# A change to a kernel

A Trainium2 kernel in Tile. Each change is traced through the code before it is run; then its result is given, and at the end why.

## The inputs

From the reference program:

~~~python
kernel_name = 'mk_perceiver_d1_seqx_r4_4cc269'
~~~

The reference program's inputs, by name, type and shape:

~~~text
x: float32 [8, 64, 512]
ctx_2048: float32 [8, 1601, 512]
L0_xattn_ln_w: float32 [512]
L0_xattn_ln_b: float32 [512]
L0_xattn_wq: float32 [2048, 512]
L0_xattn_wq_scale: float32 []
L0_xattn_q_in_scale: float32 [512]
L0_xattn_wqx: float32 [2048, 512]
L0_xattn_wqx_scale: float32 []
L0_xattn_qx_in_scale: float32 [512]
L0_xattn_wk: float32 [1024, 512]
L0_xattn_wk_scale: float32 []
L0_xattn_k_in_scale: float32 [512]
L0_xattn_wv: float32 [1024, 512]
L0_xattn_wv_scale: float32 []
L0_xattn_v_in_scale: float32 [512]
L0_xattn_w_kv_x: float32 [2048, 512]
L0_xattn_qln_w: float32 [128]
L0_xattn_qln_b: float32 [128]
L0_xattn_kln_w: float32 [128]
L0_xattn_kln_b: float32 [128]
L0_xattn_qxln_w: float32 [128]
L0_xattn_qxln_b: float32 [128]
L0_xattn_kxln_w: float32 [128]
L0_xattn_kxln_b: float32 [128]
L0_xattn_wproj: float32 [512, 4096]
L0_xattn_proj_w_scale: float32 []
L0_xattn_proj_in_scale: float32 []
L0_xattn_proj_smooth: float32 [4096]
L0_attn_w_qkv: float32 [512, 8192]
L0_attn_w_z: float32 [512, 4096]
L0_attn_w_b: float32 [512, 32]
L0_attn_w_a: float32 [512, 32]
L0_attn_conv_w: float32 [8192, 4]
L0_attn_dt_bias: float32 [32]
L0_attn_a_log: float32 [32]
L0_attn_norm_w: float32 [128]
L0_attn_w_out: float32 [4096, 512]
L0_ffn_gate_w: float32 [8, 512]
L0_ffn_w1: float32 [8, 1024, 512]
L0_ffn_w2: float32 [8, 512, 1024]
L0_ffn_w3: float32 [8, 1024, 512]
~~~

## The kernel

This version passes the check below. Parts that the changes do not touch are left out, as marked.

~~~python
import math
from contextlib import ExitStack
import concourse.bass as bass
import concourse.tile as tile
from concourse import mybir
from concourse.masks import make_identity
F32 = mybir.dt.float32
F16 = mybir.dt.float16
BF = mybir.dt.bfloat16
U16 = mybir.dt.uint16
AF = mybir.ActivationFunctionType
ALU = mybir.AluOpType
AX = mybir.AxisListType
PSUM = bass.MemoryType.PSUM
DRAM = bass.MemoryType.DRAM
B, S, H, G, D, SC = 8, 64, 512, 8, 128, 1601
NTOK = B * S
TCH = [(t, min(128, SC - t)) for t in range(0, SC, 128)]
NT = len(TCH)
KBLK = [(0, 404), (404, 404), (808, 404), (1212, 389)]
SCP = NT * 128
ISQ = 1.0 / math.sqrt(D)
WS = 64.0
PSC = 1024.0
class Kern:
    CAP = 192
    def __init__(self, nc, tc, I, out, dbg=None):
        self.nc, self.tc, self.I, self.out, self.dbg = nc, tc, I, out, dbg or {}
        self.uid = 0
    def t(self, pool, shape, dt, tag, bufs=None):
        self.uid += 1
        kw = {} if bufs is None else {"bufs": bufs}
        return pool.tile(shape, dt, tag=tag, name=f"{tag}_{self.uid}", **kw)
    def dump(self, name, ap, where=None):
        if name in self.dbg:
            d = self.dbg[name]
            self.nc.sync.dma_start(d if where is None else d[where], ap)
    def rsqrt(self, pool, src, shape, tag):
        o = self.t(pool, shape, F32, tag)
        n = 1
        for s in shape[1:]:
            n *= s
        if len(shape) == 2:
            e = self.mhalf[: shape[0], :n]
        else:
            e = self.mhalf[: shape[0], :n].rearrange("p (a b) -> p a b", a=shape[1])
        self.nc.gpsimd.tensor_tensor(o, src, e, ALU.pow)
        return o
    def consts(self, pool):
        nc = self.nc
        self.ident = self.t(pool, [128, 128], F32, "ident")
        make_identity(nc, self.ident)
        self.mhalf = self.t(pool, [128, 64], F32, "mhalf")
        nc.gpsimd.memset(self.mhalf, -0.5)
        self.ones = self.t(pool, [128, 1], F16, "ones16")
        nc.gpsimd.memset(self.ones, 1.0)
    def col(self, pool, name, n, tag):
        t = self.t(pool, [128, n], F32, tag)
        self.nc.scalar.dma_start(t, self.I[name])
        return t
    def bc(self, pool, name, n, tag):
        t = self.t(pool, [128, n], F32, tag)
        self.nc.scalar.dma_start(t, self.I[name].broadcast_to([128, n]))
        return t
    def layer_stats(self, sp, x, n, eps, tag, bias_scale=1.0):
        nc = self.nc
        st = self.t(sp, [128, n, 6], F32, tag + "st")
        mv = self.t(sp, [128, n, 2], F32, tag + "mv")
        for c in range(n):
            nc.vector.bn_stats(st[:, c, :], x[:, c, :])
        for c in range(n):
            nc.vector.bn_aggr(mv[:, c, :], st[:, c, :])
        ve = self.t(sp, [128, n], F32, tag + "ve")
        nc.vector.tensor_scalar(ve, mv[:, :, 1], 1.0, eps, ALU.mult, ALU.add)
        rs = self.rsqrt(sp, ve, [128, n], tag + "rs")
        return mv, rs
    def normalize(self, out, x, mv, rs, n):
        for c in range(n):
            self.nc.vector.tensor_scalar(
                out[:, c, :], x[:, c, :], mv[:, c, 0:1], rs[:, c : c + 1], ALU.subtract, ALU.mult
            )
    def fp8(self, pool, y, out, shape, tag):
        nc = self.nc
        nc.vector.tensor_scalar(y, y, -448.0, None, ALU.max)
        e = self.t(pool, shape, BF, tag + "e", bufs=1)
        nc.vector.tensor_scalar(e.bitcast(U16), y.bitcast(U16), 0x7F80, None, ALU.bitwise_and)
        m = self.t(pool, shape, F32, tag + "m", bufs=1)
        nc.vector.tensor_scalar(m, e, 2.0**-6, 1.5 * 2.0**20, ALU.max, ALU.mult)
        s = self.t(pool, shape, F32, tag + "s", bufs=1)
        nc.vector.tensor_tensor(s, y, m, ALU.add)
        nc.gpsimd.tensor_tensor(out, s, m, ALU.subtract)
    def phase_x(self):
        nc, tc, I = self.nc, self.tc, self.I
        GP = 2
        f2 = lambda x: x.rearrange("p a b -> p (a b)")
        with ExitStack() as c:
            P = lambda n, b, **k: c.enter_context(tc.tile_pool(name=n, bufs=b, **k))
            one, sm, wk, cx = P("xone", 1), P("xsm", 3), P("xwk", 2), P("xcx", 2)
            pk, psc, po = P("xpk", 2, space=PSUM), P("xpsc", 2, space=PSUM), P("xpo", 2, space=PSUM)
            pv, px = P("xpv", 1, space=PSUM), P("xpx", 1, space=PSUM)
            names = ("qx", "q", "k", "v")
            lw, lb = self.col(one, "L0_xattn_ln_w", 4, "lw"), self.col(one, "L0_xattn_ln_b", 4, "lb")
            isc = {n: self.col(one, f"L0_xattn_{n}_in_scale", 4, "isc" + n) for n in names}
            wsc = {n: self.bc(one, f"L0_xattn_w{n}_scale", 1, "wsc" + n) for n in names}
            lnw = {n: self.col(one, f"L0_xattn_{n}ln_w", 1, "lnw" + n) for n in ("qx", "q", "k", "kx")}
            lnb = {n: self.col(one, f"L0_xattn_{n}ln_b", 1, "lnb" + n) for n in ("qx", "q", "k", "kx")}
            rsm = self.col(one, "L0_xattn_proj_smooth", 32, "rsm")
            nc.vector.reciprocal(rsm, rsm)
            nc.vector.tensor_scalar(rsm, rsm, 1.0 / (PSC * WS), None, ALU.mult)
            kw, kb = lnw["kx"], lnb["kx"]
            kb2 = [self.t(one, [128, 1], F16, f"kb{i}") for i in range(2)]
            nc.scalar.copy(kb2[0], kb)
            nc.vector.tensor_tensor(kb2[1], kb, kb2[0], ALU.subtract)
            def split_kv(j):
                for ic in range(4):
                    st = self.t(wk, [128, 8, 128], F32, "s")
                    nc.sync.dma_start(
                        f2(st), I["L0_xattn_w_kv_x"][ic * 128 : (ic + 1) * 128, j * 1024 : (j + 1) * 1024]
                    )
                    if j == 0:
                        m = self.t(sm, [128, 8], F32, "wm")
                        nc.vector.tensor_reduce(m, st, AX.X, ALU.add)
                        nc.vector.tensor_scalar(m, m, 1.0 / 128, None, ALU.mult)
                        nc.vector.tensor_tensor(st, st, m.unsqueeze(2).broadcast_to([128, 8, 128]), ALU.subtract)
                    hl = [self.t(wk, [128, 8, 128], F16, f"P{i}", bufs=1) for i in range(2)]
                    nc.scalar.activation(hl[0], st, AF.Copy, scale=WS)
                    nc.vector.scalar_tensor_tensor(out=hl[1], in0=st, scalar=WS, in1=hl[0], op0=ALU.mult, op1=ALU.subtract)
                    for i in range(2):
                        nc.sync.dma_start(self.kvD[j, :, :, i, ic, :].rearrange("g p d -> p g d"), hl[i])
            def load_kv(j, g):
                w = self.t(cx, [128, 2, 4, 128], F16, "wkx" if j == 0 else "wvx")
                nc.sync.dma_start(w, self.kvD[j, g])
                return w
            xc = [self.t(wk, [128, 2, 512], F32, f"pT{i}") for i in range(2)]
            for k in range(4):
                nc.sync.dma_start(xc[k // 2][:, k % 2, :], I["x"][k * 128 : (k + 1) * 128, :])
            for _ in range(2):
                for i in range(2):
                    mv, rs = self.layer_stats(sm, xc[i], 2, 1e-5, "la")
                    self.normalize(xc[i], xc[i], mv, rs, 2)
            hT = [self.t(wk, [128, 2, 512], F32, f"pT{i}") for i in range(2)]
            for ic in range(4):
                p = self.t(po, [128, 4, 128], F32, "po")
                for k in range(4):
                    nc.tensor.transpose(p[:, k, :], xc[k // 2][:, k % 2, ic * 128 : (ic + 1) * 128], self.ident)
                nc.scalar.activation(
                    hT[ic // 2][:, ic % 2, :], f2(p), AF.Identity, scale=lw[:, ic : ic + 1], bias=lb[:, ic : ic + 1]
                )
            def quantize(name):
                rsc = self.t(sm, [128, 4], F32, "rsc")
                nc.vector.reciprocal(rsc, isc[name])
                xq = self.t(one, [128, 4, 512], F16, "xq" + name)
                for ic in range(4):
                    for o in (slice(0, 256), slice(256, 512)):
                        y = self.t(wk, [128, 256], BF, "ybf", bufs=1)
                        nc.vector.tensor_scalar(
                            y, hT[ic // 2][:, ic % 2, o], rsc[:, ic : ic + 1], 448.0, ALU.mult, ALU.min
                        )
                        self.fp8(wk, y, xq[:, ic, o], [128, 256], "fo")
                return xq
            def norm_heads(p, name, n, q):
                st, mv = self.t(sm, [128, 4, 6], F32, "lst"), self.t(sm, [128, 4, 2], F32, "lmv")
                for a in range(n):
                    nc.vector.bn_stats(st[:, a, :], p[:, a, :])
                for a in range(n):
                    nc.vector.bn_aggr(mv[:, a, :], st[:, a, :])
                ve, nm = self.t(sm, [128, 4], F32, "lve"), self.t(sm, [128, 4], F32, "lnm")
                for a, w in ((slice(0, n), wsc[name]),) if name != "qk" else ((slice(0, 2), wsc["q"]), (slice(2, 3), wsc["k"])):
                    nc.vector.tensor_scalar(ve[:, a], mv[:, a, 1], w, w, ALU.mult, ALU.mult)
                nc.vector.tensor_scalar(ve[:, :n], ve[:, :n], 1e-5, None, ALU.add)
                rs = self.rsqrt(sm, ve[:, :n], [128, n], "lrs")
                for a, w in ((slice(0, n), wsc[name]),) if name != "qk" else ((slice(0, 2), wsc["q"]), (slice(2, 3), wsc["k"])):
                    nc.vector.tensor_scalar(rs[:, a], rs[:, a], w, None, ALU.mult)
                nc.vector.scalar_tensor_tensor(out=nm[:, :n], in0=mv[:, :n, 0], scalar=-1.0, in1=rs, op0=ALU.mult, op1=ALU.mult)
                for a in range(n):
                    nc.scalar.activation(q[:, a, :], p[:, a, :], AF.Identity, scale=rs[:, a : a + 1], bias=nm[:, a : a + 1])
            def parts(w, l, wst, s):
                nc.scalar.activation(w, wst, AF.Identity, scale=s)
                nc.vector.scalar_tensor_tensor(out=l, in0=wst, scalar=s, in1=w, op0=ALU.mult, op1=ALU.subtract)
            def queries(ob, xq):
                W = [self.t(wk, [128, 4, 512], F16, f"w{i}", bufs=1) for i in range(2)]
                for o in (slice(0, 256), slice(256, 512)):
                    wst = self.t(wk, [128, 4, 256], F32, "wst", bufs=1)
                    nc.sync.dma_start(
                        wst, I["L0_xattn_wqx"][:, ob * 512 + o.start : ob * 512 + o.stop].rearrange("(c p) o -> p c o", p=128)
                    )
                    for ic in range(4):
                        parts(W[0][:, ic, o], W[1][:, ic, o], wst[:, ic, :], isc["qx"][:, ic : ic + 1])
                for k in range(4):
                    p = self.t(psc, [128, 4, 128], F32, "psc")
                    for ic in range(4):
                        for j in range(2):
                            nc.tensor.matmul(
                                f2(p), xq[:, ic, k * 128 : (k + 1) * 128], W[j][:, ic, :],
                                start=(ic == 0 and j == 0), stop=(ic == 3 and j == 1),
                            )
                    q = self.t(wk, [128, 4, 128], F32, "pT1")
                    norm_heads(p, "qx", 4, q)
                    p2 = self.t(po, [128, 4, 128], F32, "po")
                    for a in range(4):
                        nc.tensor.transpose(p2[:, a, :], q[:, a, :], self.ident)
                    n32 = self.t(wk, [128, 2, 4, 64], F32, "oT0")
                    nc.scalar.activation(
                        n32, p2.rearrange("p a (b s) -> p b a s", b=2), AF.Identity, scale=lnw["qx"], bias=lnb["qx"]
                    )
                    st = [self.t(wk, [128, 2, 4, 64], F16, f"sqk{i}", bufs=1) for i in range(2)]
                    nc.scalar.copy(st[0], n32)
                    nc.gpsimd.tensor_tensor(st[1], n32, st[0], ALU.subtract)
                    for i in range(2):
                        nc.sync.dma_start(
                            self.qxD[2 * k : 2 * k + 2, i, :, ob * 4 : ob * 4 + 4, :].rearrange("b d h s -> d b h s"), st[i]
                        )
            xq, GW = {}, {}
            def group_weights(g):
                W = [self.t(wk, [128, 4, 512], F16, f"w{i}", bufs=1) for i in range(2)]
                for n, o, m in (("q", 0, 256), ("k", 256, 128), ("v", 384, 128)):
                    wst = self.t(wk, [128, 4, 256], F32, "wst", bufs=1)
                    nc.sync.dma_start(
                        wst[:, :, :m], I[f"L0_xattn_w{n}"][:, g * m : (g + 1) * m].rearrange("(c p) o -> p c o", p=128)
                    )
                    for ic in range(4):
                        parts(W[0][:, ic, o : o + m], W[1][:, ic, o : o + m], wst[:, ic, :m], isc[n][:, ic : ic + 1])
                GW[g] = W
# ... lines 224 to 228 left out
            def attend(g, k):
                W = GW[g]
                p = self.t(px, [128, 4, 128], F32, "px")
                for n, o, m in (("q", 0, 2), ("k", 2, 1), ("v", 3, 1)):
                    for ic in range(4):
                        for j in range(2):
                            nc.tensor.matmul(
                                f2(p[:, o : o + m, :]), xq[n][:, ic, k * 128 : (k + 1) * 128], W[j][:, ic, o * 128 : (o + m) * 128],
                                start=(ic == 0 and j == 0), stop=(ic == 3 and j == 1),
                            )
                v = [self.t(wk, [128, 128], F16, f"sv{i}", bufs=1) for i in range(2)]
                nc.scalar.activation(v[0], p[:, 3, :], AF.Identity, scale=vsc)
                nc.vector.scalar_tensor_tensor(out=v[1], in0=p[:, 3, :], scalar=vsc, in1=v[0], op0=ALU.mult, op1=ALU.subtract)
                q = self.t(wk, [128, 3, 128], F32, "sq32", bufs=1)
                norm_heads(p, "qk", 3, q)
                yield
                p = self.t(px, [128, 3, 128], F32, "px")
                for a in range(3):
                    nc.tensor.transpose(p[:, a, :], q[:, a, :], self.ident)
                n32 = self.t(wk, [128, 3, 128], F32, "sq32", bufs=1)
                nc.scalar.activation(n32[:, 0:2, :], p[:, 0:2, :], AF.Identity, scale=lnw["q"], bias=lnb["q"])
                nc.scalar.activation(n32[:, 2, :], p[:, 2, :], AF.Identity, scale=lnw["k"], bias=lnb["k"])
# ... lines 251 to 280 left out
                yield
            cT, cN, qx = {}, {}, {}
            def load(b):
                hs, ls = [], []
                for ic in range(4):
                    h, l = self.t(cx, [128, SC], F16, "cTh", bufs=5), self.t(cx, [128, SC], F16, "cTl", bufs=5)
                    for t0, tn in ((0, 401), (401, 400), (801, 400), (1201, 400)):
                        st = self.t(cx, [128, 512], F32, "cst")[:, :tn]
                        ts = slice(t0, t0 + tn)
                        nc.sync.dma_start(st, I["ctxT"][b, ic * 128 : (ic + 1) * 128, ts])
                        nc.scalar.copy(h[:, ts], st)
                        nc.gpsimd.tensor_tensor(l[:, ts], st, h[:, ts], ALU.subtract)
                    hs.append(h)
                    ls.append(l)
                cT[b] = (hs, ls)
            def load_n(b):
                hs, ls = [], []
                for t0, tn in TCH:
                    st = self.t(cx, [128, 512], F32, "cst")
                    nc.sync.dma_start(st[:tn], I["ctx"][b, t0 : t0 + tn, :])
                    h, l = self.t(cx, [128, 512], F16, "cNh", bufs=14), self.t(cx, [128, 512], F16, "cNl", bufs=14)
                    nc.scalar.copy(h[:tn], st[:tn])
                    nc.gpsimd.tensor_tensor(l[:tn], st[:tn], h[:tn], ALU.subtract)
                    hs.append(h)
                    ls.append(l)
                cN[b] = (hs, ls)
            def load_q(b):
                qx[b] = self.t(cx, [128, 2, 16, 64], F16, "qx", bufs=1)
                nc.sync.dma_start(qx[b], self.qxD[b].rearrange("i d h s -> d i h s"))
            st = {}
            def stage_k(n):
                b, g = divmod(n, G)
                kh, kl = self.t(wk, [128, SC], F16, "kh", bufs=3), self.t(wk, [128, SC], F16, "kl", bufs=3)
                sqh, sql = self.t(wk, [128, SCP], F16, "sqh", bufs=1), self.t(wk, [128, SCP], F16, "sql", bufs=1)
                nc.gpsimd.memset(sqh[:, SC:], 0.0)
                nc.gpsimd.memset(sql[:, SC:], 0.0)
                w = load_kv(0, g)
                for t0, tn in KBLK:
                    p = self.t(pk, [128, 512], F32, "pk")[:, :tn]
                    ts = slice(t0, t0 + tn)
                    for ic in range(4):
                        self.mm3(p, [w[:, i, ic, :] for i in range(2)], [z[ic][:, ts] for z in cT[b]], ic == 0, ic == 3)
                    nc.scalar.activation(kh[:, ts], p, AF.Identity, scale=kw)
                    sq = self.t(wk, [128, 404], F32, "sq")[:, :tn]
                    nc.scalar.activation(sq, p, AF.Square, scale=1.0 / 16)
                    nc.vector.scalar_tensor_tensor(
                        out=kl[:, ts], in0=p, scalar=kw, in1=kh[:, ts], op0=ALU.mult, op1=ALU.subtract
                    )
                    nc.gpsimd.tensor_scalar(sqh[:, ts], sq, 1.0, 0.0, ALU.mult, ALU.add)
                    nc.gpsimd.tensor_tensor(sql[:, ts], sq, sqh[:, ts], ALU.subtract)
                st[n] = dict(kh=kh, kl=kl, sqh=sqh, sql=sql)
            def stage_v(n):
# ... lines 333 to 335 left out
                for j in range(NT):
                    for i, q in enumerate((z["sqh"], z["sql"])):
                        nc.tensor.matmul(p[:, j : j + 1], q[:, j * 128 : j * 128 + 128], self.ones, start=i == 0, stop=i == 1)
                q2 = qx[b][:, :, 2 * g : 2 * g + 2, :].rearrange("p i h s -> p i (h s)")
                for i, (a, x) in enumerate(((0, 0), (0, 1), (1, 0))):
                    nc.tensor.matmul(p[:, 15:16], q2[:, a, :], kb2[x], start=i == 0, stop=i == 2)
# ... lines 342 to 346 left out
            def stage_b(n):
                z = st[n]
                p = self.t(pv, [NT, 128], F32, "pv")
                nc.tensor.transpose(p, z["r"], self.ident)
                rr = self.t(sm, [NT, 128], F32, "rr")
                nc.vector.tensor_copy(rr, p)
                nc.sync.dma_start(self.rsD[n].rearrange("o (j p) -> (o j) p", j=NT), rr)
                rb = self.t(wk, [128, SCP], F32, "rb", bufs=1)
                nc.sync.dma_start(rb, self.rsD[n].broadcast_to([128, SCP]))
                z["rb"] = rb
            def stage_s(n):
                b, g = divmod(n, G)
                z = st[n]
                q2 = qx[b][:, :, 2 * g : 2 * g + 2, :].rearrange("p i h s -> p i (h s)")
                s = self.t(wk, [128, SC], F32, "s")
                mx = self.t(sm, [128, 4], F32, "mx")
                for k, (t0, tn) in enumerate(KBLK):
                    p = self.t(psc, [128, 512], F32, "psc")[:, :tn]
                    ts = slice(t0, t0 + tn)
                    for i, (a, x) in enumerate(((0, "kh"), (0, "kl"), (1, "kh"))):
                        nc.tensor.matmul(p, q2[:, a, :], z[x][:, ts], start=i == 0, stop=i == 2)
                    nc.vector.tensor_tensor_reduce(
                        out=s[:, ts], in0=p, in1=z["rb"][:, ts], scale=1.0, scalar=-3e38, op0=ALU.mult, op1=ALU.max,
                        accum_out=mx[:, k : k + 1],
                    )
                m = self.t(sm, [128, 1], F32, "m")
                nc.vector.tensor_reduce(m, mx, AX.X, ALU.max)
                nc.vector.tensor_tensor(m, m, z["cq"], ALU.add)
                nb = self.t(sm, [128, 1], F32, "nb")
                nc.vector.tensor_scalar(nb, m, z["cq"], -ISQ, ALU.subtract, ALU.mult)
                su = self.t(sm, [128, 1], F32, "su")
                nc.scalar.activation(s, s, AF.Exp, bias=nb, scale=ISQ, accum_out=su)
                nc.vector.reciprocal(su, su)
                nc.vector.tensor_scalar(su, su, PSC, None, ALU.mult)
                P2 = [self.t(wk, [128, SCP], F16, f"P{i}", bufs=1) for i in range(2)]
                for x in P2:
                    nc.gpsimd.memset(x[:, SC:], 0.0)
                nc.vector.tensor_scalar(P2[0][:, :SC], s, su, None, ALU.mult)
                nc.vector.scalar_tensor_tensor(
                    out=P2[1][:, :SC], in0=s, scalar=su, in1=P2[0][:, :SC], op0=ALU.mult, op1=ALU.subtract
                )
                gi = n % GP
                if gi == 0:
                    pT[n // GP] = [self.t(wk, [128, NT, GP, 128], F16, f"pT{i}") for i in range(2)]
                for i in range(2):
                    nc.sync.dma_start_transpose(pT[n // GP][i][:, :, gi, :], P2[i])
                del st[n]
            pT = {}
            def stage_o(j):
                b, g0 = divmod(j * GP, G)
                d = pT.pop(j)
                oT = [self.t(wk, [128, 4, GP, 128], F16, f"oT{i}") for i in range(2)]
                w = [load_kv(1, g0 + gi) for gi in range(GP)]
                for ic in range(4):
                    p = self.t(po, [128, GP, 128], F32, "po")
                    cs = slice(ic * 128, ic * 128 + 128)
                    for k, (t0, tn) in enumerate(TCH):
                        self.mm3(p, [z[k][:tn, cs] for z in cN[b]], [z[:tn, k] for z in d], k == 0, k == NT - 1)
                    nc.scalar.copy(oT[0][:, ic], p)
                    nc.vector.tensor_tensor(oT[1][:, ic], p, oT[0][:, ic], ALU.subtract)
                p = self.t(po, [128, GP, 128], F32, "po")
                for gi in range(GP):
                    for ic in range(4):
                        self.mm3(p[:, gi, :], [w[gi][:, i, ic, :] for i in range(2)], [z[:, ic, gi, :] for z in oT], ic == 0, ic == 3)
                self.quant_out(wk, p, 2 * GP, rsm[:, 16 + 2 * g0 : 16 + 2 * g0 + 2 * GP], b, 16 + 2 * g0)
            split_kv(0)
            load(0)
            xqx = quantize("qx")
            for ob in range(4):
                queries(ob, xqx)
            split_kv(1)
            load_n(0)
            for m in ("q", "k", "v"):
                xq[m] = quantize(m)
            NN = B * G
            items = [(g, k) for g in range(G) for k in range(4)]
            todo = []
            for g, k in items:
                todo.append((g, k))
            gen = None
            nsteps, total = 0, 4 * len(items)
            for n in range(NN + 5):
                if n < NN:
                    stage_k(n)
                if n - 1 in range(0, NN, G):
                    load_q((n - 1) // G)
                if 0 <= n - 1 < NN:
                    stage_v(n - 1)
                if n % G == 2 and n // G + 1 < B:
                    load(n // G + 1)
                    load_n(n // G + 1)
                if 0 <= n - 2 < NN:
                    stage_s(n - 2)
                if n >= 4 and (n - 4) % GP == GP - 1:
                    stage_o((n - 4) // GP)
                if 0 <= n - 1 < NN:
                    stage_b(n - 1)
                while n >= 3 and nsteps < total and nsteps < (n - 2) * total / 56:
                    if gen is None:
                        g, k = todo.pop(0)
                        if k == 0:
                            group_weights(g)
                        gen = attend(g, k)
                    next(gen, None)
                    nsteps += 1
                    if nsteps % 4 == 0:
                        next(gen, None)
                        gen = None
    def quant_out(self, pool, po, nh, rsm, b, h0):
        nc = self.nc
        y32 = self.t(pool, [128, 4, 64], F32, "y32", bufs=1)
        pv = po.rearrange("p a (h s) -> p a h s", s=64)
        r = rsm.unsqueeze(1).broadcast_to([128, 2, 2]) if nh == 2 else rsm.rearrange("p (a h) -> p a h", a=2)
        nc.vector.tensor_tensor(
            y32.rearrange("p (a h) s -> p a h s", a=2), pv, r.unsqueeze(3).broadcast_to([128, 2, 2, 64]), ALU.mult
        )
        y = self.t(pool, [128, 4, 64], BF, "ybf", bufs=1)
        nc.vector.tensor_scalar(y, y32, 448.0, None, ALU.min)
        cq = self.t(pool, [128, 4, 64], F16, "cq")
        self.fp8(pool, y, cq, [128, 4, 64], "fo")
        if nh == 2:
            self.nc.sync.dma_start(self.cqD[:, b : b + 2, h0 : h0 + 2, :], cq.rearrange("p (b h) s -> p b h s", b=2))
        else:
            nc.sync.dma_start(self.cqD[:, b, h0 : h0 + nh, :], cq)
    def wblock(self, pool, src, scale, tag="wb", tagw=None, stb=1):
        nc = self.nc
        st = self.t(pool, [128, 4, 512], F32, tag + "s", bufs=stb)
        nc.sync.dma_start(st, src.rearrange("(c p) o -> p c o", p=128))
        tagw = tagw or tag
        h, l = self.t(pool, [128, 4, 512], F16, tagw + "h"), self.t(pool, [128, 4, 512], F16, tagw + "l")
        nc.scalar.activation(h, st, AF.Copy if isinstance(scale, float) else AF.Identity, scale=scale)
        nc.vector.scalar_tensor_tensor(out=l, in0=st, scalar=scale, in1=h, op0=ALU.mult, op1=ALU.subtract)
        return h, l
    def split(self, hi, lo, src, scale=1.0, eng=None):
        nc = self.nc
        if scale == 1.0:
            nc.scalar.copy(hi, src)
            (eng or nc.vector).tensor_tensor(lo, src, hi, ALU.subtract)
        else:
            nc.scalar.activation(hi, src, AF.Copy, scale=scale)
            (eng or nc.vector).scalar_tensor_tensor(out=lo, in0=src, scalar=scale, in1=hi, op0=ALU.mult, op1=ALU.subtract)
    def mm3(self, p, A, Bm, first=True, last=True):
        for n, (a, b) in enumerate(((0, 0), (0, 1), (1, 0))):
            self.nc.tensor.matmul(p, A[a], Bm[b], start=first and n == 0, stop=last and n == 2)
    def ln_T(self, sm, one, pt, x, tag, keep=None, htag=None):
        mv, rs = self.layer_stats(sm, x, 4, 1e-5, tag)
        h = self.t(one, [128, 4, 512], F32, htag or tag + "h", bufs=1)
        self.normalize(h, x, mv, rs, 4)
        hT = [self.t(keep or one, [128, 4, 512], F16, f"{tag}T{i}") for i in range(2)]
        for ic in range(4):
            p = self.t(pt, [128, 4, 128], F32, "pt")
            for k in range(4):
                self.nc.tensor.transpose(p[:, k, :], h[:, k, ic * 128 : (ic + 1) * 128], self.ident)
            self.split(hT[0][:, ic, :], hT[1][:, ic, :], p.rearrange("p a b -> p (a b)"))
        return hT
    def phase_proj(self, x1):
        nc, I = self.nc, self.I
        with ExitStack() as c:
            P = lambda n, b, **k: c.enter_context(self.tc.tile_pool(name=n, bufs=b, **k))
            one, w, ps = P("pjone", 1), P("pjw", 2), P("pjps", 4, space=PSUM)
            cq = self.t(one, [128, 32, 512], F16, "cqs")
            for b in range(B):
                (nc.sync if b % 2 else nc.scalar).dma_start(cq[:, :, b * 64 : (b + 1) * 64], self.cqD[:, b])
            x = self.t(one, [128, 4, 512], F32, "x")
            nc.scalar.dma_start(x, I["x"].rearrange("(k p) d -> p k d", p=128))
# ... lines 512 to 517 left out
            for blk in range(8):
                W = self.wblock(w, I["L0_xattn_wproj"][blk * 512 : (blk + 1) * 512, :], 1.0)
                for j in range(4):
                    hd = blk * 4 + j
                    for k in range(4):
                        for i in range(2):
                            nc.tensor.matmul(
                                acc[k], cq[:, hd, k * 128 : k * 128 + 128], W[i][:, j, :],
                                start=hd == 0 and i == 0, stop=hd == 31 and i == 1,
                            )
            for k in range(4):
# ... lines 529 to 532 left out
    def phase_g(self, x1):
        nc, tc, I = self.nc, self.tc, self.I
        CK, CQ, CV, CT = 256.0, 4096.0, 64.0, 64.0
        CM = CQ / CK
        CR = 16.0
        CO = 64.0
        f2 = lambda x: x.rearrange("p a b -> p (a b)")
        with ExitStack() as c:
            P = lambda n, b, **k: c.enter_context(tc.tile_pool(name=n, bufs=b, **k))
# ... lines 542 to 571 left out
            W0 = self.wblock(w, I["L0_attn_w_qkv"][:, 2048:2560], WS)
            hT = self.ln_T(sm, wk, pt, x1, "gl", one, htag="dc")
            wab = self.t(wk, [128, 4, 64], F32, "gz")
            nc.sync.dma_start(wab[:, :, 0:32], I["L0_attn_w_a"].rearrange("(c p) o -> p c o", p=128))
# ... lines 576 to 579 left out
            for k in range(4):
                for ic in range(4):
                    ks = slice(k * 128, k * 128 + 128)
                    self.mm3(pab[:, k, :], [h[:, ic, ks] for h in hT], [w[:, ic, :] for w in wab2], ic == 0, ic == 3)
            T4 = lambda pool, tag, b=None: self.t(pool, [128, 4, 32], F32, tag, b)
            bc4 = lambda x: x.unsqueeze(1).broadcast_to([128, 4, 32])
# ... lines 586 to 591 left out
            nc.vector.tensor_scalar(beta, th, 0.5, 0.5, ALU.mult, ALU.add)
            nc.vector.scalar_tensor_tensor(out=na, in0=a, scalar=-1.0, in1=a, op0=ALU.mult, op1=ALU.min)
            nc.scalar.activation(na, na, AF.Exp)
            nc.scalar.activation(na, na, AF.Ln, bias=1.0)
# ... lines 596 to 615 left out
            def chunk(W, j, ch):
                p = self.t(pl, [128, 8, 64], F32, "pl")
                js = slice(j * 128, j * 128 + 128)
                for ic in range(4):
                    self.mm3(p.rearrange("p b t -> p (b t)"), [x[:, ic, js] for x in W], [h[:, ic, :] for h in hT], ic == 0, ic == 3)
                ac = self.t(wk, [128, 8, 64], F32, "ac", bufs=3)
                nc.scalar.activation(ac, p, AF.Identity, scale=cw[:, ch, 3:4])
# ... lines 623 to 630 left out
            def a_kq(q):
                z = G4[q]
                z["kq"] = [self.t(wk, [128, 4, 2, 512], F16, f"kq{i}", bufs=1) for i in range(2)]
                for y, (kind, cs) in enumerate((("k", CK), ("q", CQ))):
                    W = W0
                    if q + y > 0:
                        W = self.wblock(w, I["L0_attn_w_qkv"][:, (4 - 4 * y + q) * 512 : (5 - 4 * y + q) * 512], WS)
# ... lines 638 to 651 left out
                    if kind == "k":
# ... lines 653 to 661 left out
                        nc.vector.tensor_scalar(z["sr"], z["sr"], CR / (CT * CM), None, ALU.mult)
                    else:
                        z["ef"] = self.t(sm, [128, 4, 4], F32, "ef")
                        nc.vector.tensor_scalar(z["ef"], ss, 1e-6 * D * (CR * CV / CO) ** 2, None, ALU.mult)
            def a_v(q):
                z = G4[q]
                z["vb"] = []
                for hb in range(2):
                    W = self.wblock(w, I["L0_attn_w_qkv"][:, (8 + 2 * q + hb) * 512 : (9 + 2 * q + hb) * 512], WS)
# ... lines 671 to 680 left out
            def a_z(q):
                for hb in range(2):
                    W = self.wblock(w, I["L0_attn_w_z"][:, (2 * q + hb) * 512 : (2 * q + hb + 1) * 512], WS)
                    for k in range(4):
                        p = self.t(pl, [128, 512], F32, "pl")
                        for ic in range(4):
                            self.mm3(p, [h[:, ic, k * 128 : k * 128 + 128] for h in hT], [x[:, ic, :] for x in W], ic == 0, ic == 3)
                        gz = self.t(wk, [128, 512], F32, "gz")
                        nc.scalar.activation(gz, p, AF.Silu, scale=1.0 / WS)
                        nc.sync.dma_start(self.gzD[k, :, (2 * q + hb) * 512 : (2 * q + hb + 1) * 512], gz)
                        yield
# ... lines 692 to 704 left out
            def decay2(q):
                z = G4[q]
                for k in range(4):
                    d = z["dc"][:, k]
                    nc.gpsimd.tensor_tensor(
                        d, d, z["br"][:, k].rearrange("p h v -> p (h v)").unsqueeze(2).broadcast_to([128, 8, 64]), ALU.mult
                    )
            def stage_b(q, k):
                z = G4[q]
                kq = z["kq"]
                p = self.t(pb, [128, 4, 2, 64], F32, "pb")
                for kh in range(4):
                    for b2 in range(2):
                        ts = slice((2 * k + b2) * 64, (2 * k + b2) * 64 + 64)
                        self.mm3(p[b2 * 64 : b2 * 64 + 64, kh], [x[:, kh, 0, ts] for x in kq], [x[:, kh, :, ts] for x in kq])
                d = z["dc"][:, k].rearrange("p (h v) i -> p h v i", v=2)
                S32, M32 = self.t(wk, [128, 8, 64], F32, "S32"), self.t(wk, [128, 8, 64], F32, "M32")
                for y, x in enumerate((S32, M32)):
                    nc.vector.tensor_tensor(
                        x.rearrange("p (h v) i -> p h v i", v=2), p[:, :, y, :].unsqueeze(2).broadcast_to([128, 4, 2, 64]), d, ALU.mult
                    )
                for b2 in range(2):
                    for x in range(2):
                        r0 = b2 * 64 + x * 32
                        n = k * 4 + b2 * 2 + x
                        nc.sync.dma_start(
                            self.sD[q, n * 8 : n * 8 + 8].rearrange("h a i -> a h i"), S32[r0 : r0 + 32, :, x * 32 : x * 32 + 32]
                        )
                S2 = z["S", k] = self.t(wk, [128, 2, 8, 64], F16, "S2", bufs=5)
                M2 = z["M", k] = self.t(wk, [128, 2, 8, 64], F16, "M2", bufs=5)
                self.split(S2[:, 0], S2[:, 1], S32, CT)
                self.split(M2[:, 0], M2[:, 1], M32, 1.0, nc.gpsimd)
                if q == 1 and k == 1:
                    self.dump("S32", S32)
                    self.dump("M32", M32)
            def stage_c(q):
                SM = self.t(wk, [128, 32, 32], F32, "SM", bufs=1)
                nc.sync.dma_start(SM, self.sD[q])
                eng = nc.gpsimd
                X = self.t(wk, [128, 32, 32], F32, "X", bufs=1)
# ... lines 745 to 763 left out
            def stage_d(q, k):
                z = G4[q]
                n = q * 4 + k
                T, R = Tt[n % 2], Rb[n % 2]
                S2, M2 = z["S", k], z["M", k]
                U = self.t(wk, [128, 2, 8, 32], F16, "U")
# ... lines 770 to 821 left out
                for hb in range(2):
                    p = self.t(*((pl, [128, 4, 128], F32, "pl") if q == 3 else (pm, [128, 4, 128], F32, "pm")))
                    po.append(p)
                    vb = z["vb"][hb]
# ... lines 826 to 858 left out
            def w_out(q):
                G4[q]["wo"] = [
                    self.wblock(w, I["L0_attn_w_out"][(2 * q + i) * 512 : (2 * q + i + 1) * 512, :], nw, "wb", tagw="wo")
                    for i in range(2)
                ]
            def weave(*seqs):
                seqs = [list(s) for s in seqs]
                pos = [0] * len(seqs)
                while True:
                    best = None
                    for i, s in enumerate(seqs):
# ... lines 870 to 877 left out
            def steps(gen, n):
                return [lambda: next(gen, None)] * n
            def pipe(q):
                gens = [stage_d(q, k) for k in range(4)]
                out = []
                lag = 1 if q == 3 else 2
                for s in range(5 + lag * 3):
                    for k in range(4):
                        if 0 <= s - lag * k < 5:
                            out.append(lambda g=gens[k]: next(g, None))
                return out
# ... lines 889 to 891 left out
            for q in range(5):
# ... lines 893 to 905 left out
                if q < 4:
                    weave(steps(a_v(q), 9), steps(a_kq(q + 1), 9) if q < 3 else [])
                if q < 3:
                    decay2(q + 1)
            self.dump("x2", x1)
    def phase_m(self, x2):
        nc, tc, I = self.nc, self.tc, self.I
        E, CAP, FAR = 8, self.CAP, 10000
        CT = [(t, min(128, CAP - t)) for t in range(0, CAP, 128)]
        with ExitStack() as c:
            P = lambda n, b, **k: c.enter_context(tc.tile_pool(name=n, bufs=b, **k))
            keep = P("mkeep", 1)
            ov = self.t(keep, [128, 4, 8], F32, "ov")
            cnt = self.t(keep, [1, 1], mybir.dt.int32, "cnt")
            hT = [self.t(keep, [128, 4, 512], F16, f"mlT{i}") for i in range(2)]
            with ExitStack() as c2:
                self.experts(c2, x2, keep, hT, ov, cnt, CAP, CT, FAR)
            for k in range(4):
                nc.sync.dma_start(self.out[k * 128 : (k + 1) * 128, :], x2[:, k, :])
            most = nc.values_load(cnt, min_val=0, max_val=NTOK)
            with tc.If(most > CAP):
                with ExitStack() as c2:
                    self.dense(c2, x2, hT, ov)
                for k in range(4):
                    nc.sync.dma_start(self.out[k * 128 : (k + 1) * 128, :], x2[:, k, :])
    def experts(self, c, x2, keep, hT, ov, cnt, CAP, CT, FAR):
        nc, tc, I = self.nc, self.tc, self.I
        E = 8
        f2 = lambda x: x.rearrange("p a b -> p (a b)")
        P = lambda n, b, **k: c.enter_context(tc.tile_pool(name=n, bufs=b, **k))
        one, sm, w, wk = P("mone", 1), P("msm", 2), P("mw", 3), P("mwk", 2)
        pa, py, pt = P("mpa", 2, space=PSUM), P("mpy", 2, space=PSUM), P("mpt", 2, space=PSUM)
        def weights(e):
            r = {}
            for n in ("w1", "w3"):
                r[n] = [self.wblock(w, I["L0_ffn_" + n][e, :, fb * 512 : (fb + 1) * 512], WS, "wb", n, 3) for fb in range(2)]
            r["w2"] = [self.wblock(w, I["L0_ffn_w2"][e, fb * 512 : (fb + 1) * 512, :], WS, "wb", "w2", 3) for fb in range(2)]
            return r
        W = {0: weights(0)}
# ... lines 945 to 950 left out
        for ic in range(4):
            p = self.t(pt, [128, 4, 128], F32, "pt")
            for k in range(4):
                nc.tensor.transpose(p[:, k, :], h[:, k, ic * 128 : (ic + 1) * 128], self.ident)
            self.split(hT[0][:, ic, :], hT[1][:, ic, :], f2(p))
        gw = self.t(one, [128, 4, 8], F32, "gw")
        nc.sync.dma_start(gw, I["L0_ffn_gate_w"].rearrange("(c p) e -> p c e", p=128))
# ... lines 958 to 971 left out
        for k in range(4):
            for ic in range(4):
                self.mm3(p[:, k, :], [x[:, ic, k * 128 : k * 128 + 128] for x in hT], [g[:, ic, :] for g in gw2], ic == 0, ic == 3)
        pr = self.t(one, [128, 4, 8], F32, "pr")
        t4 = lambda tag: self.t(one, [128, 4], F32, tag)
# ... lines 977 to 1009 left out
        for k in range(4):
            for j in range(k + 1):
                nc.tensor.matmul(pp[:, k, :], tri if j == k else on, ms[:, j, :], start=j == 0, stop=j == k)
        slot = self.t(one, [128, 4, 8], F32, "slot")
        nc.vector.scalar_tensor_tensor(out=slot, in0=ms, scalar=-float(FAR), in1=pp, op0=ALU.mult, op1=ALU.add)
# ... lines 1015 to 1021 left out
        OT = self.t(one, [128, E, 8, 128], F16, "OT")
        Y = [self.t(one, [128, E, len(CT), 512], F16, f"Y{i}") for i in range(2)]
        def gather(e):
            O = self.t(wk, [128, 4, 256], F16, "O")
# ... lines 1026 to 1048 left out
        for e in range(E):
# ... lines 1050 to 1052 left out
            for f in range(0, 8, 2):
# ... lines 1054 to 1063 left out
                self.split(hh[0][:, f : f + 2, :], hh[1][:, f : f + 2, :], s32, 1.0, nc.gpsimd)
                if f == 0 and e + 1 < E:
                    W[e + 1] = weights(e + 1)
                if f == 2 and e + 1 < E:
                    g = gather(e + 1)
            for j, (c0, cn) in enumerate(CT):
                p = self.t(py, [128, 512], F32, "py")
                for f in range(8):
                    self.mm3(p[:cn], [x[:, f, c0 : c0 + cn] for x in hh], [x[:, f % 4, :] for x in We["w2"][f // 4]], f == 0, f == 7)
                yh, yl = Y[0][:cn, e, j, :], Y[1][:cn, e, j, :]
                s = ws[:cn, j : j + 1]
                nc.scalar.activation(yh, p[:cn], AF.Identity, scale=s)
                nc.vector.scalar_tensor_tensor(out=yl, in0=p[:cn], scalar=s, in1=yh, op0=ALU.mult, op1=ALU.subtract)
        for k in range(4):
            p = self.t(py, [128, 512], F32, "py")
            n = 0
            for e in range(E):
                for j, (c0, cn) in enumerate(CT):
                    for i in range(2):
                        nc.tensor.matmul(
                            p, OT[:cn, e, 2 * k + j, :], Y[i][:cn, e, j, :], start=n == 0, stop=n == 2 * E * len(CT) - 1
                        )
                        n += 1
            nc.vector.scalar_tensor_tensor(out=x2[:, k, :], in0=p, scalar=1.0 / WS, in1=x2[:, k, :], op0=ALU.mult, op1=ALU.add)
    def dense(self, c, x2, hT, ov):
        nc, tc, I = self.nc, self.tc, self.I
        P = lambda n, b, **k: c.enter_context(tc.tile_pool(name=n, bufs=b, **k))
        w, wk = P("dw", 2), P("dwk", 2)
        pa, py = P("dpa", 2, space=PSUM), P("dpy", 2, space=PSUM)
        nc.vector.tensor_scalar(ov, ov, 1.0 / WS, None, ALU.mult)
        for e in range(8):
            hh = [self.t(wk, [128, 8, 512], F16, f"hh{i}") for i in range(2)]
            for fb in range(2):
                W1 = self.wblock(w, I["L0_ffn_w1"][e, :, fb * 512 : (fb + 1) * 512], WS, "wa")
                W3 = self.wblock(w, I["L0_ffn_w3"][e, :, fb * 512 : (fb + 1) * 512], WS, "wc")
                for j in range(4):
                    js = slice(j * 128, j * 128 + 128)
                    pp = []
                    for n, W in ((0, W1), (1, W3)):
                        p = self.t(pa, [128, 512], F32, f"pa{n}")
                        for ic in range(4):
                            self.mm3(p, [x[:, ic, js] for x in W], [h[:, ic, :] for h in hT], ic == 0, ic == 3)
                        pp.append(p)
                    s32 = self.t(wk, [128, 512], F32, "s32")
                    nc.scalar.activation(s32, pp[0], AF.Silu, scale=1.0 / WS)
                    nc.vector.tensor_tensor(s32, s32, pp[1], ALU.mult)
                    self.split(hh[0][:, fb * 4 + j, :], hh[1][:, fb * 4 + j, :], s32)
            W2 = [self.wblock(w, I["L0_ffn_w2"][e, fb * 512 : (fb + 1) * 512, :], WS, "wd") for fb in range(2)]
            for k in range(4):
                p = self.t(py, [128, 512], F32, "py")
                for f in range(8):
                    self.mm3(
                        p, [x[:, f, k * 128 : k * 128 + 128] for x in hh], [x[:, f % 4, :] for x in W2[f // 4]], f == 0, f == 7
                    )
                nc.vector.scalar_tensor_tensor(
                    out=x2[:, k, :], in0=p, scalar=ov[:, k, e : e + 1], in1=x2[:, k, :], op0=ALU.mult, op1=ALU.add
                )
def build(nc, tc, I, out, dbg=None, phases="x0 x1 pj gd mo"):
    k = Kern(nc, tc, I, out, dbg)
    with ExitStack() as c:
        top = c.enter_context(tc.tile_pool(name="const", bufs=1))
        dr = c.enter_context(tc.tile_pool(name="dram", bufs=1, space=DRAM))
        k.consts(top)
        k.qxD = k.t(dr, [8, 2, 128, 16, 64], F16, "qxD")
        k.cqD = k.t(dr, [128, 8, 32, 64], F16, "cqD")
        k.kvD = k.t(dr, [2, G, 128, 2, 4, 128], F16, "kvD")
        k.rsD = k.t(dr, [B * G, 1, SCP], F32, "rsD")
        k.grD = k.t(dr, [4, 2, 1, 4, 8, 64], F32, "grD")
        k.gzD = k.t(dr, [4, 128, 4096], F32, "gzD")
        k.sD = k.t(dr, [4, 128, 32, 32], F32, "sD")
        k.xD = k.t(dr, [4, 2, 16, 2, 8, 1024], F16, "xD")
        if "x1" in phases:
            k.phase_x()
        if "qxD" in k.dbg:
            nc.sync.dma_start(k.dbg["qxD"], k.qxD)
            nc.sync.dma_start(k.dbg["cqD"], k.cqD if "x1" in phases else k.cqD[:, :, :16, :])
        res = c.enter_context(tc.tile_pool(name="res", bufs=1))
        x1 = k.t(res, [128, 4, 512], F32, "x1")
        if "pj" in phases:
            k.phase_proj(x1)
        elif "x1in" in I:
            nc.sync.dma_start(x1, I["x1in"].rearrange("(k p) d -> p k d", p=128))
        if "gd" in phases:
            k.phase_g(x1)
        if "mo" in phases:
            k.phase_m(x1)
def layout(inp):
    import numpy as np
    a = {n: np.asarray(v) for n, v in inp.items()}
    r = {}
    r["x"] = a["x"].reshape(512, 512)
    r["ctx"] = a["ctx_2048"]
    r["ctxT"] = a["ctx_2048"].transpose(0, 2, 1)
    X = "L0_xattn_"
    for n in ("ln_w", "ln_b"):
        r[X + n] = a[X + n].reshape(4, 128).T
    for n in ("q", "qx", "k", "v"):
        r[f"{X}w{n}"] = a[f"{X}w{n}"].T
        r[f"{X}w{n}_scale"] = a[f"{X}w{n}_scale"].reshape(1, 1)
        r[f"{X}{n}_in_scale"] = a[f"{X}{n}_in_scale"].reshape(4, 128).T
    for n in ("q", "qx", "k", "kx"):
        for s in "wb":
            r[f"{X}{n}ln_{s}"] = a[f"{X}{n}ln_{s}"].reshape(128, 1)
    r[X + "w_kv_x"] = a[X + "w_kv_x"].T
    r[X + "wproj"] = a[X + "wproj"].T
    r[X + "proj_smooth"] = a[X + "proj_smooth"].reshape(32, 128).T
    for n in ("proj_w_scale", "proj_in_scale"):
        r[X + n] = a[X + n].reshape(1, 1)
    A = "L0_attn_"
    for n in ("w_qkv", "w_z", "w_b", "w_a", "w_out"):
        r[A + n] = a[A + n]
    r[A + "conv_w"] = a[A + "conv_w"].reshape(64, 128, 4).transpose(1, 0, 2)
    for n in ("dt_bias", "a_log"):
        r[A + n] = a[A + n].reshape(1, -1)
    r[A + "norm_w"] = a[A + "norm_w"].reshape(128, 1)
    r["L0_ffn_gate_w"] = a["L0_ffn_gate_w"].T
    for n in ("w1", "w2", "w3"):
        r["L0_ffn_" + n] = a["L0_ffn_" + n].transpose(0, 2, 1)
    return {n: np.ascontiguousarray(v) for n, v in r.items()}
def kernel(**inputs):
    import numpy as np
    import concourse.bacc as bacc
    from concourse.bass_utils import run_bass_kernel_spmd
    arrays = layout(inputs)
    nc = bacc.Bacc("TRN2", target_bir_lowering=False, num_devices=1)
    I = {
        n: nc.dram_tensor(f"in_{n}", a.shape, mybir.dt.from_np(a.dtype), kind="ExternalInput").ap()
        for n, a in arrays.items()
    }
    out = nc.dram_tensor("out", (NTOK, H), F32, kind="ExternalOutput").ap()
# ... lines 1194 to 1198 left out
~~~

## The check

Each version is built for the chip and then run in the instruction-level simulator with its race detector on. The run must end, and the outputs must be finite and agree with the reference within bounds. A version can fail by a data race, a semaphore race, a deadlock, NaN or inf, wrong values, a read of memory that it has not written, or a refusal by the build. The simulator fills memory that was never written with NaN and refuses most reads of bytes that still belong to an earlier tile. Tile gives a tile its slot at its first write; tiles of one tag take their slots in the order in which the code first writes them, while other ready work may be reordered; a deadlock over slots is found when the kernel is built. The race detector takes semaphore waits and drains, with what follows from them, as order. Queue order serves between TensorE's matmuls and transposes, except in the row-tile case below; on another engine it does not order a compute instruction's write after an earlier compute instruction's read, whatever the distance. It also counts as data races, when nothing orders them, two engines on one PSUM bank and 32-partition quadrant, reads included; two matmuls from different row tiles of one tiling mode into one bank and quadrant; and two Pool instructions in which different Q7 cores both read or both write the same 16 partitions, the cores being counted from each operand's start partition. A wait on an engine's compute instruction covers its earlier compute instructions. Most reads of SBUF or PSUM bytes last written under another tensor's name are refused, padding included.

## Change 1, to the kernel above

~~~diff
--- before.py
+++ after.py
@@ -146,16 +146,18 @@
                 nc.scalar.activation(
                     hT[ic // 2][:, ic % 2, :], f2(p), AF.Identity, scale=lw[:, ic : ic + 1], bias=lb[:, ic : ic + 1]
                 )
-            def quantize(name):
+                nc.sync.dma_start(self.hTD[:, ic, :], hT[ic // 2][:, ic % 2, :])
+            def quantize(name, src=None):
                 rsc = self.t(sm, [128, 4], F32, "rsc")
                 nc.vector.reciprocal(rsc, isc[name])
                 xq = self.t(one, [128, 4, 512], F16, "xq" + name)
                 for ic in range(4):
+                    h = src[ic // 2][:, ic % 2, :] if src else self.t(cx, [128, 512], F32, "cst")
+                    if not src:
+                        nc.sync.dma_start(h, self.hTD[:, ic, :])
                     for o in (slice(0, 256), slice(256, 512)):
                         y = self.t(wk, [128, 256], BF, "ybf", bufs=1)
-                        nc.vector.tensor_scalar(
-                            y, hT[ic // 2][:, ic % 2, o], rsc[:, ic : ic + 1], 448.0, ALU.mult, ALU.min
-                        )
+                        nc.vector.tensor_scalar(y, h[:, o], rsc[:, ic : ic + 1], 448.0, ALU.mult, ALU.min)
                         self.fp8(wk, y, xq[:, ic, o], [128, 256], "fo")
                 return xq
             def norm_heads(p, name, n, q):
@@ -411,13 +413,9 @@
                 self.quant_out(wk, p, 2 * GP, rsm[:, 16 + 2 * g0 : 16 + 2 * g0 + 2 * GP], b, 16 + 2 * g0)
             split_kv(0)
             load(0)
-            xqx = quantize("qx")
+            xqx = quantize("qx", hT)
             for ob in range(4):
                 queries(ob, xqx)
-            split_kv(1)
-            load_n(0)
-            for m in ("q", "k", "v"):
-                xq[m] = quantize(m)
             NN = B * G
             items = [(g, k) for g in range(G) for k in range(4)]
             todo = []
@@ -428,6 +426,9 @@
             for n in range(NN + 5):
                 if n < NN:
                     stage_k(n)
+                if n == 0:
+                    load_n(0)
+                    split_kv(1)
                 if n - 1 in range(0, NN, G):
                     load_q((n - 1) // G)
                 if 0 <= n - 1 < NN:
@@ -441,7 +442,10 @@
                     stage_o((n - 4) // GP)
                 if 0 <= n - 1 < NN:
                     stage_b(n - 1)
-                while n >= 3 and nsteps < total and nsteps < (n - 2) * total / 56:
+                if n == 3:
+                    for m in ("q", "k", "v"):
+                        xq[m] = quantize(m)
+                while n >= 4 and nsteps < total and nsteps < (n - 3) * total / 55:
                     if gen is None:
                         g, k = todo.pop(0)
                         if k == 0:
@@ -1127,6 +1131,7 @@
         k.qxD = k.t(dr, [8, 2, 128, 16, 64], F16, "qxD")
         k.cqD = k.t(dr, [128, 8, 32, 64], F16, "cqD")
         k.kvD = k.t(dr, [2, G, 128, 2, 4, 128], F16, "kvD")
+        k.hTD = k.t(dr, [128, 4, 512], F32, "hTD")
         k.rsD = k.t(dr, [B * G, 1, SCP], F32, "rsD")
         k.grD = k.t(dr, [4, 2, 1, 4, 8, 64], F32, "grD")
         k.gzD = k.t(dr, [4, 128, 4096], F32, "gzD")
~~~

### Trace

1. The hunks in order.
   - The `hT` loop adds `nc.sync.dma_start(self.hTD[:, ic, :], ...)`, which touches `hT` (tags `pT0`/`pT1`, pool `xwk`) and the new DRAM tile.
   - `quantize` gains `src`. Without it, each `ic` takes a [128, 512] F32 tile of tag `cst` (pool `cx`, 2 slots) loaded from `hTD`. The tensor_scalar now reads `h[:, o]`.
   - The early calls: `quantize("qx", hT)` stays before the loop. `split_kv(1)`, `load_n(0)` and the q, k, v quantizations leave it.
   - In the loop, `load_n(0)` and `split_kv(1)` now follow `stage_k(0)`.
   - The three quantizations run at `n == 3`, after `stage_b(2)`. Attend steps start at n = 4 with divisor 55.
   - `build` adds `hTD`, [128, 4, 512] F32, in the `dram` pool.

2. `hTD`: who writes it? Four DMAs, one per `ic`, each covering `[:, ic, :]`, 512 columns on 128 partitions. The readers take the same slices under the same name, 4 loads for each of q, k and v. All four writes precede every read in code, and Tile tracks these accesses through the DRAM tile. The Trainium skill's DMA page says that a DMA reading an earlier DMA's output needs the earlier completion semaphore, and Tile inserts that wait. Every read byte is written.

3. Operand legality: `h[:, o]` is F32 in SBUF, 256 columns, with `rsc[:, ic:ic+1]` as a per-partition scalar and a BF output. This is the form of the old instruction with another source. For qx, `src[ic // 2][:, ic % 2, :]` followed by `[:, o]` names the old bytes. Shapes agree.

4. `hT` lifetime: after `quantize("qx", hT)` and the four store DMAs nothing reads it, so its `pT0`/`pT1` slots free earlier than before. `queries` takes `pT1` for its `q`, and `stage_s` takes both tags from n = 2. Less pressure there.

5. `kvD[1]` after the move: `split_kv(1)` is written at n = 0, and its first reader is `load_kv(1, ...)` in `stage_o(0)` at n = 5. Its `s`, `P0`, `P1` tiles come before the first `stage_s` at n = 2, which uses the same tags, and they wait on nothing later. `load_n(0)` at n = 0 fills 13 of 14 `cNh`/`cNl` slots, ahead of `stage_o(0)`. Both close.

6. Tag `cst` in code order, since first writes of a tag keep that order: `load(0)` 16 tiles, `load_n(0)` 13, then at n = 2 `load(1)` 16 and `load_n(1)` 13 (`n % G == 2 and n // G + 1 < B`), then at n = 3 the 12 tiles of `quantize`, then `load(2)` at n = 10. So the first `cst` write for `quantize("q")` stands behind all of `load_n(1)`. When can `load_n(1)` finish with its `cst` tiles?

7. `load_n(1)` needs `cNh` slots: `bufs=14`, of which batch 0 holds 13. Its first chunk fits in the 14th. Its second `h` needs a batch 0 tile released, and each is read in every `stage_o(j)` with b = 0. From `b, g0 = divmod(j * GP, G)`, that is j = 0, 1, 2, 3, at n = 5, 7, 9, 11. Each such call reads `z[k][:tn, cs]` for all four `ic`. So no batch 0 `cNh` slot comes back before `stage_o(3)` has reached the last pass of its `ic` loop. Meanwhile chunks 1 and 2 of `load_n(1)` fill both `cst` slots: each `st` is released only after the `scalar.copy` into `h` and the Pool subtraction that read it. Chunk 1 cannot copy. `quantize("q")` therefore gets no `cst` slot before `stage_o(3)`.

8. Could `load(1)` block even sooner? `cTh` has 5 slots, 4 held by batch 0 until `stage_k(7)`. `stage_k(7)` needs a `kh` slot (3), so `stage_s(4)`, which needs a `pT` slot from `stage_o(0)`'s matmuls. None of these needs a q/k/v quantization, so this part clears.

9. Does `stage_o(3)` need `quantize`? `stage_o` ends in `quant_out(wk, ...)`, which writes `y = self.t(pool, [128, 4, 64], BF, "ybf", bufs=1)`. The pool is `wk`, the same that `quantize` uses for `"ybf"`, also one slot. In code order, the 24 `ybf` tiles of q, k, v at n = 3 precede that of `stage_o(0)` at n = 5. So `quant_out` of j = 0 stops at its `ybf` write until `quantize` has written all of its own, and the first of these needs `h` from `cst`.

10. How far can the `stage_o` calls get with `ybf` blocked?
    - j = 0: four `po` tiles rotate and free. The final `p` is read into `y32` (`bufs=1`) and freed, but `y32` stays held, because its reader is the blocked `y` write.
    - j = 1: four `po` tiles rotate. The final `p` takes a slot, and its `y32` write has no slot. One `po` slot is held.
    - j = 2: the four `po` tiles pass through the other slot. The final `p` then takes it, and its `y32` write waits too. Both `po` slots are held.
    - j = 3: `p = self.t(po, [128, GP, 128], F32, "po")` has no slot, so its matmuls over `cN[0]` cannot start.

11. The cycle is closed: quantize's `cst` waits for `load_n(1)`'s tiles; those for a `cNh` slot; that for `stage_o(3)`; that for a `po` slot held by j = 1 and j = 2; those for `y32`, held by j = 0; that for `ybf`, queued behind `quantize`. Can reordering of ready work escape? Each link is either a slot whose tiles are first written in code order or a true read. Before the change `quantize` read `hT` ahead of the loop, so `cst` served only the context loads and the cycle lacked its first link.

12. Attend at n = 4: it reads `xq["q"]`, which by then is assigned in Python, so the new bound raises no missing key. At n = 4, `nsteps < 1 * 128 / 55` gives 3 steps; by n = 58 the bound is 128, inside the 69 trips. Lines inside `attend` are partly left out, but the cycle does not use them.

13. Weighing: the data moves (`hTD`, `kvD`, `cN`) close on ordering and on bytes written. The slot cycle over `cst`, `cNh`, `po`, `y32` and `ybf` holds on every schedule. The forecast is a deadlock over slots, found while the kernel is built.

Verdict before the run: it deadlocks (chance of passing: 4 in 100).

### Result

The version deadlocked.

~~~text
DeadlockException: Deadlock detected!
Tile wst_1095_4743 (needed by I-4744, InstDMACopy from kernel.py::220) is waiting for a slot of tag 'wst' of pool 'xwk' (bufs=1); all of that tag's slots are held by wst_1094_4733.
Tile w0_1092_4731 (needed by I-4735, InstActivation from kernel.py::180) is waiting for a slot of tag 'w0' of pool 'xwk' (bufs=1); all of that tag's slots are held by w0_686_2498.
Tile cNh_457_1773 (needed by I-1775, InstTensorCopy from kernel.py::304) is waiting for a slot of tag 'cNh' of pool 'xcx' (bufs=14); all of that tag's slots are held by cNh_341_1336, cNh_344_1342, cNh_347_1348, cNh_350_1354, cNh_353_1360, cNh_356_1366, cNh_359_1372, cNh_362_1378, cNh_365_1384, cNh_368_1390, cNh_371_1396, cNh_374_1402, cNh_377_1408, cNh_454_1767.
Tile cst_462_1783 (needed by I-1784, InstDMACopy from kernel.py::302) is waiting for a slot of tag 'cst' of pool 'xcx' (bufs=2); all of that tag's slots are held by cst_456_1771, cst_459_1777.
Tile qx_1441_6882 (needed by I-6883, InstDMACopy from kernel.py::311) is waiting for a slot of tag 'qx' of pool 'xcx' (bufs=1); all of that tag's slots are held by qx_937_4014.
Tile wvx_1240_5624 (needed by I-5625, InstDMACopy from kernel.py::132) is waiting for a slot of tag 'wvx' of pool 'xcx' (bufs=2); all of that tag's slots are held by wvx_1136_4975, wvx_1137_4977.
Tile po_1138_4979 (needed by I-4980, InstMatmult from kernel.py::494) is waiting for a slot of tag 'po' of pool 'xpo' (bufs=2); all of that tag's slots are held by po_850_3600, po_961_4265.
Tile P0_1236_5614 (needed by I-5616, InstMemset from kernel.py::385) is waiting for a slot of tag 'P0' of pool 'xwk' (bufs=1); all of that tag's slots are held by P0_1188_5381.
Tile P1_1237_5615 (needed by I-5617, InstMemset from kernel.py::385) is waiting for a slot of tag 'P1' of pool 'xwk' (bufs=1); all of that tag's slots are held by P1_1189_5382.
[cut]
~~~

## Trying a fix

Steps 6, 7, 10 and 11 found this cycle. cst_456 and cst_459 hold `cst` while cNh_457 waits on 14 `cNh` slots; po_1138 waits on po_850 and po_961. Putting `quantize` before `load(1)` and `load_n(1)` breaks the cycle without another buffer.

~~~diff
--- before.py
+++ after.py
@@ -434,4 +434,7 @@
                 if 0 <= n - 1 < NN:
                     stage_v(n - 1)
+                if n == 2:
+                    for m in ("q", "k", "v"):
+                        xq[m] = quantize(m)
                 if n % G == 2 and n // G + 1 < B:
                     load(n // G + 1)
@@ -443,7 +446,4 @@
                 if 0 <= n - 1 < NN:
                     stage_b(n - 1)
-                if n == 3:
-                    for m in ("q", "k", "v"):
-                        xq[m] = quantize(m)
                 while n >= 4 and nsteps < total and nsteps < (n - 3) * total / 55:
                     if gen is None:
~~~

The 12 `cst` tiles of `quantize` now follow only `load(0)` and `load_n(0)`, whose 13 `cNh` tiles fit in 14 slots. The 24 `ybf` tiles can then drain before `stage_o(0)`. No tag grows and no space is added. The remaining risk is a second slot cycle in the delayed attend steps, whose lines are partly left out; their order against `stage_o` changes by one trip, so this weighs little. Chance of passing: 88 in 100.

The patched version passed the check.

The run confirms that written order was the fault: with `quantize` ahead of `load(1)` and `load_n(1)`, the build finds no slot deadlock and the check passes, though the patched version was not run on a chip. It cures the fault. It gives up placing `quantize` after `stage_b(2)`, and makes `load(1)` queue behind 12 `cst` tiles.

## Why change 1 failed

The deciding rule belongs to Tile as the check describes it: tiles of one tag are first written in the order in which the code writes them, so a tile can wait for a slot behind loads whose data it never reads. Before the change, `quantize` read `hT` directly and all its calls stood ahead of the loop. Its `ybf` tiles therefore came before those of `stage_o` without waiting for any context load of batch 1.

On a chip. The build stops while the instructions are being ordered, so no program exists and nothing reaches a chip.

The trace in hindsight. Steps 6, 7, 9, 10 and 11 decided it, and they hold. The printed part of the message shows the full `cNh`, `cst` and `po`, but not `ybf` or `y32`, so those two links rest on the code.

Step 8 is right that its part needs no q, k or v quantization, but its link from the `kh` slot to `pT` is false. The `kh` tile of n = 4 is freed by the matmuls of `stage_s(4)`, which need no `pT` slot. Only the transposing DMAs at the end of `stage_s(4)` write the third `pT` pair and wait on `stage_o(0)`'s matmuls. The verdict does not rest on that link.

The failing build stopped before any simulation, so it did not test the `hTD` and `kvD` ordering of step 2 and step 5. The patched version passed with both moves in place.

To carry over. When a computation is moved into a pipelined loop and given a staging tile of a shared tag, list the tiles of that tag written before it, and check that none waits for a slot freed only by work that needs the moved computation's result, or a slot of a tag whose tiles the moved computation writes first.
